# A change to a kernel

A Trainium2 kernel in raw Bass. Each change is traced through the code before it is run; then its result is given, and at the end why.

## The inputs

From the reference program:

~~~python
kernel_name = 'mk_adj_resnorm_d4_adj_r2_21c3e9'
~~~

The reference program's inputs, by name, type and shape:

~~~text
x: float32 [8192, 128]
adj: int32 [8192, 8192]
L0_gnn_a: float32 [256, 1]
L1_gnn_W_fc: float32 [128, 128]
L1_gnn_b_fc: float32 [128]
L1_gnn_w_att: float32 [256]
L1_gnn_b_att: float32 []
L2_gnn_W_w: float32 [128, 128]
L2_gnn_W_b: float32 [128]
L2_gnn_a: float32 [256, 1]
L3_gnn_W: float32 [128, 128]
L3_gnn_a: float32 [256, 1]
~~~

## The kernel

This version passes the check below. Parts that the changes do not touch are left out, as marked.

~~~python
from contextlib import ExitStack
import concourse.bass as bass
from concourse import mybir
P = 128
D = 128
TILES = 4
W = TILES * P
CHUNKS = 8
# ... lines 9 to 14 stand in the diff
AHEAD = 1
COMPARED = 2
SQUASHED = TILES - COMPARED
STEEP = 100.0
SLOPE = [0.01, None, 0.2, 0.2]
EPS = 1e-5
# ... lines 21 to 26 stand in the diff
AX = mybir.AxisListType
F32 = mybir.dt.float32
# ... lines 29 to 33 left out
class Chain:
    def __init__(self, engine, semaphore):
        self.engine, self.semaphore, self.at = engine, semaphore, 0
    def then(self, instruction):
        instruction.then_inc(self.semaphore, 1)
        self.at = self.at + 1
        self.engine.wait_ge(self.semaphore, self.at)
def gat4(nc, x, adj, a0, w1, b1, a1, w2, b2, a2, w3, a3, out):
    N = x.shape[0]
    NB = N // P
    S = NB // TILES
    PARTS = NB // PB
    NC = NB // 2
    TAIL = [6, 6, 6, 9]
    with ExitStack() as ctx:
        def sb(name, shape, dt, stack=ctx):
            return stack.enter_context(nc.sbuf_tensor(name, shape, dt))
        def sem(name):
            return ctx.enter_context(nc.semaphore(name))
        X = sb("X", [P, NB, D], F32)
        mask = sb("mask", [P, PARTS, TILES * PCOLS], U8)
        ident = sb("ident", [P, P], F32)
        ones = sb("ones", [P, P], F32)
        zeros = sb("zeros", [P, W], BF16)
        Wl = {1: sb("W1", [P, D], F32), 2: sb("W2", [P, D], F32), 3: sb("W3", [P, D], F32)}
# ... lines 59 to 61 left out
        bias_rows = {1: sb("bias1", [P, D], F32), 2: sb("bias2", [P, D], F32)}
# ... lines 63 to 74 left out
        tdiag = sb("tdiag", [P, P], F32)
        tmax = sb("tmax", [P, 1], F32)
        sbias = sb("sbias", [P, 1], F32)
        ccol = sb("ccol", [P, NB], F32)
        vcol = sb("vcol", [P, NB], F32)
        xsums = sb("xsums", [P, TILES, D], F32)
        xtot = sb("xtot", [P, 1], F32)
        xrows = sb("xrows", [P, P], F32)
        mean = sb("mean", [P, D], F32)
# ... lines 84 to 87 left out
        Z = sb("Z", [P, TILES, D], F32)
# ... lines 89 to 93 left out
        rstd = sb("rstd", [P, TILES], F32)
        shift = sb("shift", [P, TILES], F32)
# ... lines 96 to 104 stand in the diff
            bcols = sb("bcols", [P, P], F32, stack)
            adj_in = sb("adj_in", [P, TILES, PCOLS], I32, stack)
            bytes_in = sb("bytes_in", [P, TILES, PCOLS], U8, stack)
# ... lines 108 to 118 left out
        ps = ctx.enter_context(nc.psum_tensor("ps", [P, 8, 512], F32))
# ... lines 120 to 124 left out
        mask_saved = [sem(f"mask_saved{m}") for m in range(PARTS)]
        mask_loaded = [sem(f"mask_loaded{m}") for m in range(PARTS)]
# ... lines 127 to 129 left out
        half_made = sem("half_made")
# ... lines 131 to 134 left out
        arows_kept = sem("arows_kept")
        bias_scored = sem("bias_scored")
# ... lines 137 to 142 stand in the diff
        pair_made = sem("pair_made")
        pair_free = sem("pair_free")
# ... lines 145 to 162 left out
        tdiag_made = sem("tdiag_made")
        tparts_spread = sem("tparts_spread")
# ... lines 165 to 167 left out
        x_summed = sem("x_summed")
        xrows_made = sem("xrows_made")
        mean_summed = sem("mean_summed")
        mean_kept = sem("mean_kept")
        y_full_made = sem("y_full_made")
        y_raw_made = sem("y_raw_made")
# ... lines 174 to 179 stand in the diff
        w_made = sem("w_made")
        w_high_made = sem("w_high_made")
# ... lines 182 to 199 left out
        def sums0(slot):
            return ps[:, bass.ds(2 * slot, 2), :].rearrange("p k (t e) -> p (k t) e", t=2)
        def sumsT(slot):
# ... lines 203 to 209 stand in the diff
            return ps[:, mean_bank(l), 0:D] if l else ps[:, mean_bank(0), P:P + D]
        def mean_of(l):
            return ps[:, mean_bank(l), 0:D] if l else mean[:, :]
# ... lines 213 to 218 left out
        def w_sums(l, s):
            if l == 0:
                return ps[:, w_bank(s), :]
# ... lines 222 to 227 stand in the diff
            return (l - 1) * S + q
        block = ctx.enter_context(nc.Block())
        @block.sync
        def _(sp):
            def load_piece(s, m, t):
                g = s * PARTS + m
                if not (isinstance(g, int) and g == 0):
                    if t >= COMPARED:
                        if isinstance(g, int) and g == 1:
# ... lines 237 to 244 stand in the diff
                sp.dma_start(X[:, QB * xq * k:QB * xq * (k + 1), :].rearrange("p (c b) d -> p c (b d)", b=QB),
                             x_v[:, xq * k:xq * (k + 1), :]).then_inc(x_loaded[k], 16)
            for t in range(TILES):
                load_piece(0, 0, t)
            def superblock0(s, last):
                for m in range(PARTS):
                    for t in range(TILES):
                        if m + 1 < PARTS:
                            load_piece(s, m + 1, t)
                        elif not last:
                            load_piece(s + 1, 0, t)
                    sp.wait_ge(piece_kept, TILES * (s * PARTS + m + 1))
                    sp.sem_inc(sp_waited, 1)
                    sp.dma_start(scratch[s, m].bitcast(I32), words[:, m, :]).then_inc(mask_saved[m], 16)
# ... lines 259 to 262 left out
            def load_part(l, s, m):
                if l == 1 or (l == 2 and isinstance(s, int)):
                    sp.wait_ge(pair_made, ((l * S + s - 1) * PARTS + m + 1) * CHUNKS)
# ... lines 266 to 277 left out
        def _(pool):
            nc.gpsimd.memset(ident[:, :], 0.0).then_inc(ident_zeroed, 1)
# ... lines 280 to 283 left out
            pool.sem_inc(low_made, RING)
            def norm(l, s):
                pool.wait_ge(moments_made, 2 * (l * S + s + 1))
                nc.gpsimd.tensor_tensor(rstd[:, :], spread[:, :], power[:, :], ALU.pow).then_inc(rstd_made, 1)
                pool.wait_ge(rstd_made, l * S + s + 1)
                nc.gpsimd.tensor_tensor(shift[:, :], minus[:, :], rstd[:, :], ALU.mult).then_inc(norm_ready, 1)
            def low_w(n, columns):
                pool.wait_ge(w_high_made, n + 1)
                nc.gpsimd.tensor_tensor(w_low[:, columns], wcol[:, columns], w_high[:, columns].bitcast(F32),
                                        ALU.subtract).then_inc(w_low_made, 1)
            def add_new(l, s):
                n = l * S + s
                pool.wait_ge(x_new, n + 1)
                if not (isinstance(n, int) and n == 0):
# ... lines 298 to 304 stand in the diff
                pool.wait_ge(high_made, split_count(l, s, c + 1))
                nc.gpsimd.tensor_tensor(split_lo[:, c % RING, :], split[:, c % RING, :],
                                        split_hi[:, c % RING, :].bitcast(F32), ALU.subtract).then_inc(low_made, 1)
            def low_values(l, q):
                pool.wait_ge(y_high_made, y_count(l, q + 1))
                if l == 1:
                    b = slice(TILES * q, TILES * (q + 1))
                    nc.gpsimd.tensor_tensor(y1_r[:, b, 1, :], y1_raw[:, q % 2, :, :],
                                            y1_r[:, b, 0, :].bitcast(F32), ALU.subtract).then_inc(y_made, 1)
                else:
# ... lines 315 to 320 stand in the diff
                    if first and c % 2 == 1 and c // 2 + AHEAD < S:
                        low_values(l, c // 2 + AHEAD)
                    if c == 2 * CHUNKS - 1 and not first:
# ... lines 324 to 326 left out
            for l in range(LAYERS):
# ... lines 328 to 332 left out
                    for q in range(S if l == 1 else AHEAD):
                        low_values(l, q)
# ... lines 335 to 348 stand in the diff
                        add_new(l, s)
                else:
# ... lines 351 to 357 left out
        def _(act):
            act.sem_inc(x_kept, 16)
            act.dma_start(arows[0][:, :, :].rearrange("p h k -> p (h k)"),
                          a0.rearrange("(a k) -> a k", a=1).broadcast_to([P, 2 * D])).then_inc(scores_loaded, 16)
# ... lines 362 to 364 left out
            for l, w in ((1, w1), (2, w2), (3, w3)):
                act.dma_start(Wl[l][:, :], w).then_inc(consts_loaded, 16)
# ... lines 367 to 371 left out
            for l, w in ((1, w1), (2, w2), (3, w3)):
                act.dma_start(Wnat[l][:, 0:D], w[DL:D, :].broadcast_to([P, D])).then_inc(consts_loaded, 16)
# ... lines 374 to 383 stand in the diff
                if t == 0 and not (isinstance(s, int) and s == 0):
                    act.wait_ge(pair_made, ((s - 1) * PARTS + m + 1) * CHUNKS)
                    act.wait_ge(mask_saved[m], 16 * s)
                nc.scalar.activation(halves[:, m, t, :], ps[:, 4 + t, :].bitcast(U16), ACT.Copy)\
                    .then_inc(piece_kept, 1)
            def high_values(l, q):
# ... lines 390 to 398 left out
                    v = v.rearrange("p (c b) -> p c b", b=2)[:, :, 1]
                nc.scalar.activation(raw[:, q % 2, :, DL], v, ACT.Copy).then_inc(y_raw_made, 1)
# ... lines 401 to 407 stand in the diff
                    act.wait_ge(w_asked, s + 1)
                    act.sem_inc(act_waited, 1)
                    nc.scalar.activation(w, w, ACT.Exp, scale=1.0 - SLOPE[l]).then_inc(w_made, 1)
                    act.wait_ge(w_made, s + 1)
                    nc.scalar.activation(w_high[:, bass.ds(TILES * s, TILES)], w, ACT.Copy).then_inc(w_high_made, 1)
                if not (isinstance(n, int) and n == 0):
                    act.wait_ge(w_spread, n)
                act.sem_inc(act_waited, 1)
# ... lines 416 to 427 stand in the diff
                    act.wait_ge(pair_made, (s - 1) * NC)
                nc.scalar.activation(w_rows[:, bass.ds(s % 2, 1), :].rearrange("p a i -> p (a i)"),
                                     ps[:, w_bank(s), :], ACT.Copy).then_inc(w_kept, 1)
# ... lines 431 to 436 stand in the diff
                    if l:
                        nc.scalar.activation(wcol[:, :], wcol[:, :], ACT.Exp, scale=1.0 - SLOPE[l])\
                            .then_inc(w_made, 1)
                        act.wait_ge(w_made, S + l - 1)
                        nc.scalar.activation(w_high[:, :], wcol[:, :], ACT.Copy).then_inc(w_high_made, 1)
                nc.scalar.activation(vcol[:, :], vcol[:, :], ACT.Exp).then_inc(exps_made, 1)
                act.wait_ge(exps_made, l + 1)
# ... lines 444 to 459 stand in the diff
                for q in range(S if l == 1 else AHEAD):
                    high_values(l, q)
            def keep_sums(l, s):
                if l == 1:
                    act.wait_ge(pair_free, RING + (S + s + 1) * NC)
                else:
                    act.wait_ge(split_free, RING + split_count(l, s + 1, 0))
                nc.scalar.activation(aggr[:, :], sumsT(s % 2), ACT.Copy).then_inc(aggr_kept, 1)
# ... lines 468 to 470 left out
            def normalise(l, s):
                act.wait_ge(norm_ready, l * S + s + 1)
                if l < LAYERS - 1:
                    act.wait_ge(scored, (l + 1) * S + s)
                    if not (isinstance(s, int) and l * S + s == 0):
                        act.wait_ge(x_added, l * S + s)
                act.wait_ge(x_kept, 16 * (l * S + s + 1))
                for t in range(TILES):
                    last = nc.scalar.activation(Xnew[:, t, :], Z[:, t, :], ACT.Identity,
                                                bias=shift[:, t:t + 1], scale=rstd[:, t:t + 1])
                last.then_inc(x_new, 1)
                act.wait_ge(x_new, l * S + s + 1)
                if l < LAYERS - 1:
                    act.dma_start(X[:, bass.ds(TILES * s, TILES), :], Xnew[:, :, :]).then_inc(x_kept, 16)
# ... lines 485 to 510 stand in the diff
                if l == LAYERS - 1:
                    elu(s)
                normalise(l, s)
# ... lines 514 to 547 left out
                    tail(l, S - 1)
# ... lines 549 to 563 stand in the diff
                    last = pe.transpose(ps[:, 4 + t, c * P:(c + 1) * P],
                                        bytes32[:, t, c * P:(c + 1) * P], ident[:, :])
                last.then_inc(piece_turned, 1)
            pe.wait_ge(ident_made, 1)
            def make_constants():
                pe.wait_ge(consts_loaded, 16 * 12)
                pe.wait_ge(mean_kept, 1)
                for l in (1, 2, 3):
                    pe.transpose(ps[:, 2, 0:P], Wl[l][:, :], ident[:, :]).then_inc(w_turned, 1)
# ... lines 573 to 581 left out
                pe.matmul(ps[:, 2, 0:2], bcols[:, :], acol[2][:, :], start=True, stop=True)\
                    .then_inc(bias_scored, 1)
# ... lines 584 to 592 stand in the diff
                if l == 0 and not (isinstance(n, int) and n == 0):
                    pe.wait_ge(w_kept, n)
                if isinstance(n, int) and n == 0:
                    pe.wait_ge(ones_cast, 1)
                for part in range(2):
                    last = pe.matmul(w_sums(l, s), ones_r[:, :],
                                     w_diag[:, part, :, :].rearrange("p t i -> p (t i)"),
                                     start=part == 0, stop=part == 1)
# ... lines 601 to 633 stand in the diff
                    pe.wait_ge(y0_made, 2)
                    pe.wait_ge(w_kept, 1)
            def superblock0(s, slot, first, last):
# ... lines 637 to 656 stand in the diff
                        if m == 3 and c == 0 and not last:
                            pe.wait_ge(w_kept, s + 2)
                        if c < TILES and (not end or not last):
                            turn_piece(s if not end else s + 1, (m + 1) % PARTS, c)
                        if m == 2 and c == CHUNKS - 1 and not last:
                            pe.wait_ge(piece_kept, TILES * (s * PARTS + 3) + 1)
                            spread_w(0, s + 1)
                if first:
                    pe.wait_ge(arows_kept, 3)
                    pe.wait_ge(bias_kept, 1)
            def natural_sums(l, s):
# ... lines 668 to 670 left out
                for t in range(TILES):
                    last = pe.matmul(NAT[:, t, 0:VC], aggr[:, t * P:(t + 1) * P], Wnat[l][:, :],
                                     start=t % 2 == 0, stop=True, skip_group_check=True)
                last.then_inc(rows_summed, 1)
            def superblock(l, s, first, last):
                to = sumsT(s % 2)
                for c in range(NC):
# ... lines 678 to 682 left out
                    if l == 1:
                        pe.wait_ge(pair_made, (S + s) * NC + c + 1)
                        for b in range(2):
                            for part in range(2):
                                mm = pe.matmul(to, y1_r[:, 2 * c + b, part, :], bits_r[:, c % RING, b, :],
                                               start=opens and b + part == 0, stop=ends and b + part == 2,
                                               skip_group_check=True)
                        mm.then_inc(pair_free, 1)
                    else:
                        pe.wait_ge(full_made, split_count(l, s, c + 1))
                        pe.matmul(to, y_full[:, c, :], full[:, c % RING, :], start=opens, stop=False,
                                  skip_group_check=True).then_inc(full_free, 1)
                        if first and c % 2 == 0:
                            pe.wait_ge(y_made, y_count(l, c // 2 + 1))
                        high, low = split_hi[:, c % RING, :], split_lo[:, c % RING, :]
# ... lines 698 to 701 left out
                        pe.matmul(to, y_split_r[:, c, 0, :], low, start=False, stop=ends,
                                  skip_group_check=True).then_inc(split_free, 1)
# ... lines 704 to 725 left out
        def _(dve):
            chain = Chain(dve, vec_step)
            nc.vector.memset(ones[:, :], 1.0).then_inc(fills_made, 1)
            nc.vector.memset(zeros[:, :], 0.0).then_inc(fills_made, 1)
            nc.vector.memset(half[:, :], -0.5 * STEEP).then_inc(half_made, 1)
            dve.wait_ge(fills_made, 1)
            nc.vector.tensor_copy(ones_r[:, :], ones[:, :]).then_inc(ones_cast, 1)
            def compare_piece(s, m, t):
                g = s * PARTS + m
                dve.wait_ge(adj_loaded[t], 16 * (g + 1))
# ... lines 736 to 742 stand in the diff
                for h in which or ((0, 1) if l in HAS_S else (1,)):
                    last = nc.vector.scalar_tensor_tensor(
                        (G, Z)[h][:, t, :], rows, 1.0, arows[l][:, h, :], ALU.mult, ALU.mult,
                        accum_out=scores[:, bass.ds(TILES * s + t, 1), h])
                if t == TILES - 1:
                    last.then_inc(scored, 1)
# ... lines 749 to 763 left out
            def make_constants():
                step = Chain(dve, const_step)
# ... lines 766 to 770 left out
                for l in bias_rows:
                    nc.vector.scalar_tensor_tensor(Wnat[l][:, 0:D], bias_rows[l][:, :], ident[:, DL:D],
                                                   Wnat[l][:, 0:D], ALU.mult, ALU.add).then_inc(wnat_made, 1)
                for l in (1, 2, 3):
# ... lines 775 to 777 left out
                    nc.vector.tensor_copy(WT[:, :], ps[:, 2, 0:P]).then_inc(w_turn_kept, 1)
# ... lines 779 to 786 left out
                nc.vector.tensor_copy(bdot[:, :], ps[:, 2, 0:2]).then_inc(bias_kept, 1)
# ... lines 788 to 790 left out
            def between(l):
                dve.wait_ge(scored, (l + 1) * S)
                chain.then(nc.vector.tensor_reduce(tpart[:, :], scores[:, :, 1], AX.X, ALU.max))
                dve.wait_ge(ident_made, 1)
# ... lines 795 to 801 stand in the diff
                                                       ALU.mult, ALU.min))
                    if l == 2:
                        chain.then(nc.vector.tensor_tensor(sbias[:, :], tmax[:, :], beta[:, :], ALU.add))
# ... lines 805 to 808 left out
                nc.vector.tensor_scalar(vcol[:, :], tcol[:, :], KAPPA, None, ALU.subtract)\
                    .then_inc(exponents_made, 1)
# ... lines 811 to 826 stand in the diff
                if l > 1:
                    v = vcol[:, :].rearrange("p (c b) -> p c b", b=2)
                    nc.vector.tensor_copy(y_full[:, :, DL], v[:, :, 0])
                    nc.vector.tensor_tensor(y_full[:, :, 0:DL],
# ... lines 831 to 836 stand in the diff
                for b in range(2):
                    if l < 2:
                        to, made = (pair, bits_r)[l][:, ring, b, :], pair_made
                    elif b == 0:
                        dve.wait_ge(full_free, split_count(l, s, CHUNKS * m) + c + 1)
                        to, made = full[:, ring, :], full_made
                    else:
                        dve.wait_ge(low_made, split_count(l, s, CHUNKS * m) + c + 1)
                        to, made = split[:, ring, :], split_made
                    k = 2 * c + b
                    bits = quads[:, m, :, bass.ds(k // QB, 1), :, k % QB].rearrange("p t c i -> p t (c i)")
                    weights = to.rearrange("p (t i) -> p t i", t=TILES)
                    if l == 1:
                        done = nc.vector.tensor_copy(weights, bits)
                    else:
                        rows = w_rows[:, slot, :] if l == 0 else ps[:, 6 + slot, :]
                        done = nc.vector.scalar_tensor_tensor(
                            weights, rows.rearrange("p (t i) -> p t i", t=TILES),
                            ccol[:, bass.ds(PB * m + c * 2 + b, 1)], bits, ALU.max, ALU.mult)
                    if b or l > 1:
                        done.then_inc(made, 1)
            def tail(l, s, slot, base):
                chain.at = base
# ... lines 860 to 866 stand in the diff
                chain.then(nc.vector.tensor_tensor(den[:, :], got[:, :, D], flag[:, :], ALU.add))
                chain.then(nc.vector.reciprocal(rinv[:, :], den[:, :]))
                yield
                dve.wait_ge(mean_summed if l else mean_kept, l + 1)
# ... lines 871 to 902 left out
                dve.sem_inc(dve_waited, 1)
# ... lines 904 to 907 left out
                nc.vector.tensor_scalar(minus[:, :], mv[:, :, 0], -1.0, None, ALU.mult).then_inc(moments_made, 1)
            def superblock(l, s, slot, first, last, base):
                for m in range(PARTS):
# ... lines 911 to 918 left out
                    if l == 0 and first and m == 0:
                        constants = make_constants()
# ... lines 921 to 927 stand in the diff
                            score_s(s + 1, c)
# ... lines 929 to 969 left out
~~~

## The check

Each version is built for the chip and then run in the instruction-level simulator with its race detector on. The run must end, and the outputs must be finite and agree with the reference within bounds. A version can fail by a data race, a semaphore race, a deadlock, NaN or inf, wrong values, a read of memory that it has not written, or a refusal by the build. The simulator fills memory that was never written with NaN and refuses most reads of bytes that still belong to an earlier tile.

## Change 1, to the kernel above

~~~diff
--- before.py
+++ after.py
@@ -9,6 +9,8 @@
 PB = 2 * CHUNKS
 PCOLS = PB * P
 RING = 8
+RING0 = 4
+SLOTS0 = 2
 QB = 4
 QUADS = PB // QB
 LAYERS = 4
@@ -21,6 +23,7 @@
 KAPPA = 8.0
 CAP = 78.0
 VC = D + 1
+VP = D + 2
 DL = D - 1
 ALU = mybir.AluOpType
 ACT = mybir.ActivationFunctionType
@@ -96,9 +99,12 @@
         Xnew = sb("Xnew", [P, TILES, D], F32)
         aggr = sb("aggr", [P, W], F32)
         with ExitStack() as stack:
-            pair = sb("pair", [P, RING, 2, W], F32, stack)
+            pair = sb("pair", [P, RING0, 2, W], F32, stack)
+            high0 = sb("high0", [P, SLOTS0, W], F32R, stack)
+            low0 = sb("low0", [P, SLOTS0, W], F32R, stack)
             w_rows = sb("w_rows", [P, 2, W], F32, stack)
-            y = sb("y", [P, NB, VC], F32, stack)
+            y0 = sb("y0", [P, 3 * NB // 4, VC], F32, stack)
+            y0_r = sb("y0_r", [P, NB // 4, 2, VP], F32R, stack)
             arows[0] = sb("arows0", [P, 2, D], F32, stack)
             avec = sb("avec", [P, 2, P], F32, stack)
             WT = sb("WT", [P, D], F32, stack)
@@ -137,6 +143,9 @@
         wnat_made = sem("wnat_made")
         piece_compared = sem("piece_compared")
         piece_first = sem("piece_first")
+        piece_early = sem("piece_early")
+        high0_made = sem("high0_made")
+        low0_made = sem("low0_made")
         piece_squashed = sem("piece_squashed")
         piece_turned = sem("piece_turned")
         piece_kept = sem("piece_kept")
@@ -174,6 +183,8 @@
         y_high_made = sem("y_high_made")
         y0_made = sem("y0_made")
         y0_more = sem("y0_more")
+        y0_high = sem("y0_high")
+        y0_low = sem("y0_low")
         y_made = sem("y_made")
         s_scored = sem("s_scored")
         w_asked = sem("w_asked")
@@ -203,7 +214,8 @@
             return ps[:, bass.ds(slot, 1), :].rearrange("p k i -> p (k i)")
         NAT = ps[:, 2:4, :].rearrange("p k (t e) -> p (k t) e", t=2)
         X_SUM = ps[:, 3, 0:1]
-        T_SPREAD = ps[:, 5, 2 * P:3 * P]
+        def tparts(l):
+            return ps[:, 5 if l else 7, 2 * P:3 * P]
         def mean_bank(l):
             return 4 if l else 3
         def mean_sums(l):
@@ -222,6 +234,14 @@
             return ps[:, bass.ds(6 + s % 2, 1), :].rearrange("p a i -> p (a i)")
         def w_count(l, s):
             return s_before[l] + s
+        def is_split0(c, b):
+            return b == 1 and c % 2 == 1
+        def split0(m, c):
+            return m * QUADS + c // 2
+        def full0(m, k):
+            return 3 * (m * QUADS + k // QB) + k % QB
+        def split0_count(s, n):
+            return s * PARTS * QUADS + n
         def split_count(l, s, c):
             return ((l - 2) * S + s) * NC + c
         def y_count(l, q):
@@ -237,8 +257,10 @@
                             sp.wait_ge(piece_first, t - COMPARED + 1)
                         else:
                             sp.wait_ge(piece_squashed, (g - 2) * SQUASHED + t - COMPARED + 1)
+                    elif isinstance(g, int) and g == 1:
+                        sp.wait_ge(piece_early, t + 1)
                     else:
-                        sp.wait_ge(piece_compared, (g - 1) * COMPARED + t + 1)
+                        sp.wait_ge(piece_compared, (g - 2) * COMPARED + t + 1)
                 sp.dma_start(adj_in[:, t, :], adj_v[s, t, m]).then_inc(adj_loaded[t], 16)
             xq = NB // QB // 4
             for k in range(4):
@@ -298,7 +320,8 @@
                     pool.wait_ge(x_added, n)
                 nc.gpsimd.tensor_tensor(xsums[:, :, :], xsums[:, :, :], Xnew[:, :, :], ALU.add).then_inc(x_added, 1)
             def zero_sums(l):
-                pool.wait_ge(x_summed, l + 1)
+                if l:
+                    pool.wait_ge(x_summed, l)
                 nc.gpsimd.memset(xsums[:, :, :], 0.0).then_inc(xsums_zeroed, 1)
                 pool.wait_ge(xsums_zeroed, l + 1)
             def low_weights(l, s, c):
@@ -315,6 +338,21 @@
                     b = slice(2 * q, 2 * q + 2)
                     nc.gpsimd.tensor_tensor(y_split_r[:, b, 1, :], y_split_raw[:, q % 2, :, :],
                                             y_split_r[:, b, 0, :].bitcast(F32), ALU.subtract).then_inc(y_made, 1)
+            def low_weights0(s, m, j):
+                n = m * QUADS + j
+                pool.wait_ge(high0_made, split0_count(s, n + 1))
+                nc.gpsimd.tensor_tensor(low0[:, n % SLOTS0, :], pair[:, (2 * j + 1) % RING0, 1, :],
+                                        high0[:, n % SLOTS0, :].bitcast(F32), ALU.subtract).then_inc(low0_made, 1)
+            def superblock0(s, first, last):
+                for m in range(PARTS):
+                    for j in range(QUADS):
+                        low_weights0(s, m, j)
+                        if m == 0 and j == QUADS - 1 and not last:
+                            low_w(s + 1, bass.ds(TILES * (s + 1), TILES))
+                        if m == 1 and j == QUADS - 1 and not first:
+                            norm(0, s - 1)
+                        if m == 2 and j == 1 and not first:
+                            add_new(0, s - 1)
             def superblock(l, s, first):
                 for c in range(NC):
                     low_weights(l, s, c)
@@ -335,14 +373,12 @@
                 if l < LAYERS - 1:
                     zero_sums(l)
                 if l == 0:
-                    low_w(1, slice(TILES, 2 * TILES))
-                    with pool.Fori(0, S - 2) as s:
-                        low_w(s + 2, bass.ds(TILES * (s + 2), TILES))
-                        norm(l, s)
-                        add_new(l, s)
-                    for s in (S - 2, S - 1):
-                        norm(l, s)
-                        add_new(l, s)
+                    superblock0(0, True, False)
+                    with pool.Fori(1, S - 1) as s:
+                        superblock0(s, False, False)
+                    superblock0(S - 1, False, True)
+                    norm(l, S - 1)
+                    add_new(l, S - 1)
                 elif l == 1:
                     with pool.Fori(0, S) as s:
                         norm(l, s)
@@ -374,10 +410,11 @@
             def squash_piece(s, m, t):
                 g = s * PARTS + m
                 act.wait_ge(adj_loaded[t], 16 * (g + 1))
-                if not (isinstance(g, int) and g == 0):
+                early = isinstance(g, int) and g == 0
+                if not early:
                     act.wait_ge(piece_turned, TILES * (g - 1) + t + 1)
                 nc.scalar.activation(bytes_in[:, t, :], adj_in[:, t, :], ACT.Sigmoid, bias=half[:, :], scale=STEEP)\
-                    .then_inc(piece_squashed, 1)
+                    .then_inc(piece_early if early else piece_squashed, 1)
             def keep_piece(s, m, t):
                 n = (s * PARTS + m) * TILES + t
                 act.wait_ge(piece_turned, n + 1)
@@ -401,7 +438,7 @@
                 act.wait_ge(y_raw_made, y_count(l, q + 1))
                 to = y1_r[:, TILES * q:TILES * (q + 1), 0, :] if l == 1 else y_split_r[:, 2 * q:2 * q + 2, 0, :]
                 nc.scalar.activation(to, raw[:, q % 2, :, :], ACT.Copy).then_inc(y_high_made, 1)
-            def make_diag(l, s):
+            def high_diag(l, s):
                 n = w_count(l, s)
                 if l == 0:
                     w = wcol[:, bass.ds(TILES * s, TILES)]
@@ -416,12 +453,16 @@
                 for t in range(TILES):
                     nc.scalar.activation(w_diag[:, 0, t, :], ident[:, :], ACT.Identity,
                                          scale=wcol[:, bass.ds(TILES * s + t, 1)])
+            def low_diag(l, s):
                 act.wait_ge(w_low_made, s + 1 if l == 0 else S + l - 1)
                 act.sem_inc(act_waited, 1)
                 for t in range(TILES):
                     last = nc.scalar.activation(w_diag[:, 1, t, :], ident[:, :], ACT.Identity,
                                                 scale=w_low[:, bass.ds(TILES * s + t, 1)])
                 last.then_inc(diag_made, 1)
+            def make_diag(l, s):
+                high_diag(l, s)
+                low_diag(l, s)
             def keep_w(l, s):
                 act.wait_ge(w_spread, w_count(l, s) + 1)
                 if l == 0 and not (isinstance(s, int) and s < 2):
@@ -431,6 +472,12 @@
             def between(l):
                 if l:
                     act.wait_ge(x_kept, 16 * (l * S + 1))
+                else:
+                    act.wait_ge(half_made, 1)
+                    for t in range(COMPARED):
+                        squash_piece(0, 0, t)
+                    for t in range(COMPARED):
+                        keep_piece(0, 0, t)
                 act.wait_ge(exponents_made, l + 1)
                 if l != 1:
                     nc.scalar.activation(ccol[:, :], ccol[:, :], ACT.Exp)
@@ -444,16 +491,19 @@
                 if l in HAS_S:
                     make_diag(l, 0)
                 if l == 0:
-                    nc.scalar.activation(y[:, :, D], vcol[:, :], ACT.Copy).then_inc(y0_made, 1)
-                if l == 0:
-                    keep_w(l, 0)
-                if l == 0:
-                    act.wait_ge(half_made, 1)
-                    for t in range(TILES):
+                    for t in range(COMPARED, TILES):
                         keep_piece(0, 0, t)
-                if l == 0:
+                    keep_w(0, 0)
+                    v = vcol[:, :].rearrange("p (q b) -> p q b", b=QB)
+                    nc.scalar.activation(y0[:, :, D].rearrange("p (q b) -> p q b", b=QB - 1), v[:, :, 0:QB - 1],
+                                         ACT.Copy).then_inc(y0_made, 1)
+                    nc.scalar.activation(y0_r[:, :, 0, D:VP], v[:, :, QB - 1:QB].broadcast_to([P, NB // QB, VP - D]),
+                                         ACT.Copy)
+                    for j in range(QUADS):
+                        done = high_value0(0, j)
+                    done.then_inc(y0_high, 1)
                     act.wait_ge(mean_summed, 1)
-                    nc.scalar.activation(mean[:, :], mean_sums(0), ACT.Copy).then_inc(mean_kept, 1)
+                    nc.scalar.activation(mean[:, :], mean_sums(0), ACT.Copy, scale=1.0 / N).then_inc(mean_kept, 1)
                     for t in range(COMPARED, TILES):
                         squash_piece(0, 1, t)
                     return
@@ -485,26 +535,48 @@
                 else:
                     act.dma_start(out_v[s], Xnew[:, :, :].rearrange("p b d -> p (b d)"))\
                         .then_inc(x_kept, 16)
-            def values0(m):
-                for k in range(PB * m, PB * (m + 1)):
-                    done = nc.scalar.activation(y[:, k, 0:D], X[:, k, :], ACT.Identity, scale=vcol[:, k:k + 1])
-                done.then_inc(y0_more, 1)
+            def high_value0(m, j):
+                k = PB * m + QB * j + QB - 1
+                return nc.scalar.activation(y0_r[:, m * QUADS + j, 0, 0:D], X[:, k, :], ACT.Identity,
+                                            scale=vcol[:, k:k + 1])
+            def values0(m, j):
+                for b in range(QB - 1):
+                    k = PB * m + QB * j + b
+                    nc.scalar.activation(y0[:, full0(m, QB * j + b), 0:D], X[:, k, :], ACT.Identity,
+                                         scale=vcol[:, k:k + 1])
+                high_value0(m, j).then_inc(y0_more, 1)
+            def high_weights0(s, m, c):
+                n = split0(m, c)
+                act.wait_ge(pair_made, s * NC + CHUNKS * m + c + 1)
+                nc.scalar.activation(high0[:, n % SLOTS0, :], pair[:, c % RING0, 1, :], ACT.Copy)\
+                    .then_inc(high0_made, 1)
             def superblock0(s, first, last):
+                if first:
+                    high_weights0(s, 0, 1)
                 for m in range(PARTS):
-                    if first and m + 1 < PARTS:
-                        values0(m + 1)
-                    if m + 1 < PARTS or not last:
-                        for t in range(TILES):
-                            keep_piece(s if m + 1 < PARTS else s + 1, (m + 1) % PARTS, t)
-                    if m + 2 < PARTS or not last:
-                        for t in range(COMPARED, TILES):
+                    end = m == PARTS - 1
+                    for t in range(TILES):
+                        if t in (1, 3):
+                            high_weights0(s, m, t + 2)
+                        if not end or not last:
+                            keep_piece(s if not end else s + 1, (m + 1) % PARTS, t)
+                        if first and not end:
+                            values0(m + 1, t)
+                    for t in range(COMPARED, TILES):
+                        if t == TILES - 1:
+                            high_weights0(s, m, CHUNKS - 1)
+                        if m + 2 < PARTS or not last:
                             squash_piece(s if m + 2 < PARTS else s + 1, (m + 2) % PARTS, t)
-                    if m == 1 and not last:
-                        make_diag(0, s + 1)
+                    if m == 0 and not last:
+                        high_diag(0, s + 1)
+                    if not end or not last:
+                        high_weights0(s if not end else s + 1, (m + 1) % PARTS, 1)
+                    if m == 0 and not last:
+                        low_diag(0, s + 1)
+                    if m == 1 and not first:
+                        normalise(0, s - 1)
                     if m == 2 and not last:
                         keep_w(0, s + 1)
-                    if m == 1 and not first:
-                        normalise(0, s - 1)
             def tail(l, s):
                 if l:
                     keep_sums(l, s)
@@ -549,15 +621,17 @@
             act.wait_ge(x_kept, 16 * (LAYERS * S + 1))
         @block.tensor
         def _(pe):
-            pe.sem_inc(pair_free, RING)
+            pe.sem_inc(pair_free, RING0)
             def turn_piece(s, m, t):
                 g = s * PARTS + m
                 if t >= COMPARED and isinstance(g, int) and g == 0:
                     pe.wait_ge(piece_first, t - COMPARED + 1)
                 elif t >= COMPARED:
                     pe.wait_ge(piece_squashed, (g - 1) * SQUASHED + t - COMPARED + 1)
+                elif isinstance(g, int) and g == 0:
+                    pe.wait_ge(piece_early, t + 1)
                 else:
-                    pe.wait_ge(piece_compared, g * COMPARED + t + 1)
+                    pe.wait_ge(piece_compared, (g - 1) * COMPARED + t + 1)
                 if not (isinstance(g, int) and g == 0):
                     pe.wait_ge(piece_kept, (g - 1) * TILES + t + 1)
                 for c in range(QUADS):
@@ -584,9 +658,9 @@
             def sum_input(k):
                 pe.wait_ge(x_loaded[k], 16)
                 for b in range(PB * k, PB * (k + 1)):
-                    last = pe.matmul(X_SUM, X[:, b, :], ones[:, 0:1], start=b == 0, stop=b == NB - 1)
+                    last = pe.matmul(mean_sums(0), ones[:, :], X[:, b, :], start=b == 0, stop=b == NB - 1)
                 if k == PARTS - 1:
-                    last.then_inc(x_summed, 1)
+                    last.then_inc(mean_summed, 1)
             def spread_w(l, s):
                 n = w_count(l, s)
                 pe.wait_ge(diag_made, n + 1)
@@ -601,33 +675,34 @@
                 last.then_inc(w_spread, 1)
             def spread_tparts(l):
                 pe.wait_ge(tdiag_made, l + 1)
-                pe.matmul(T_SPREAD, ones[:, :], tdiag[:, :], start=True, stop=True).then_inc(tparts_spread, 1)
+                pe.matmul(tparts(l), ones[:, :], tdiag[:, :], start=True, stop=True).then_inc(tparts_spread, 1)
             def between(l):
                 if l == 0:
                     pe.wait_ge(fills_made, 2)
-                    sum_input(0)
-                    sum_input(1)
+                    for k in range(4):
+                        sum_input(k)
+                    for t in range(COMPARED):
+                        turn_piece(0, 0, t)
                     spread_tparts(0)
-                    sum_input(2)
+                    for t in range(COMPARED, TILES):
+                        turn_piece(0, 0, t)
                     spread_w(0, 0)
-                    sum_input(3)
-                    for t in range(TILES):
-                        turn_piece(0, 0, t)
                 else:
                     if l == 1:
                         pe.wait_ge(piece_kept, TILES * PARTS * S)
                     spread_tparts(l)
+                    if l == 1:
+                        pe.sem_inc(pair_free, RING - RING0)
                     pe.wait_ge(x_added, l * S)
                     for t in range(TILES):
                         last = pe.matmul(X_SUM, xsums[:, t, :], ones[:, 0:1], start=t == 0, stop=t == TILES - 1)
                     last.then_inc(x_summed, 1)
-                pe.wait_ge(xrows_made, l + 1)
-                of_mean = pe.matmul(mean_sums(l), xrows[:, :], Wl[l][:, :] if l else ident[:, :],
-                                    start=True, stop=l not in bias_rows)
-                if l in bias_rows:
-                    of_mean = pe.matmul(mean_sums(l), ident[:, :], bias_rows[l][:, :],
-                                        start=False, stop=True)
-                of_mean.then_inc(mean_summed, 1)
+                    pe.wait_ge(xrows_made, l)
+                    of_mean = pe.matmul(mean_sums(l), xrows[:, :], Wl[l][:, :], start=True, stop=l not in bias_rows)
+                    if l in bias_rows:
+                        of_mean = pe.matmul(mean_sums(l), ident[:, :], bias_rows[l][:, :],
+                                            start=False, stop=True)
+                    of_mean.then_inc(mean_summed, 1)
                 if l > 1:
                     spread_w(l, 0)
                 if l == 0:
@@ -637,20 +712,36 @@
                 if not (isinstance(s, int) and s < 2):
                     pe.wait_ge(scored, S + s - 1)
                 for k in range(2):
-                    pe.matmul(sums0(slot)[:, 2 * k:2 * k + 2, 0:VC], zeros[:, 0:P], zeros[:, 0:2 * VC],
+                    pe.matmul(sums0(slot)[:, 2 * k:2 * k + 2, 0:VP], zeros[:, 0:P], zeros[:, 0:2 * VP],
                               start=True, stop=False, skip_group_check=True)
                 constants = make_constants() if first else None
                 for m in range(PARTS):
                     end = m == PARTS - 1
                     if first and m:
-                        pe.wait_ge(y0_more, m)
+                        pe.wait_ge(y0_more, QUADS * m)
                     for c in range(CHUNKS):
                         pe.wait_ge(pair_made, s * NC + CHUNKS * m + c + 1)
+                        closes = end and c == CHUNKS - 1
                         for b in range(2):
-                            for t in range(TILES):
-                                mm = pe.matmul(sums0(slot)[:, t, 0:VC], pair[:, c % RING, b, t * P:(t + 1) * P],
-                                               y[:, PB * m + 2 * c + b, :], start=False,
-                                               stop=end and c == CHUNKS - 1 and b == 1, skip_group_check=True)
+                            if is_split0(c, b):
+                                n = split0(m, c)
+                                high, low = high0[:, n % SLOTS0, :], low0[:, n % SLOTS0, :]
+                                if first and c == 1:
+                                    pe.wait_ge(y0_low, m + 1)
+                                pe.wait_ge(high0_made, split0_count(s, n + 1))
+                                for t in range(TILES):
+                                    for part in range(2):
+                                        pe.matmul(sums0(slot)[:, t, 0:VP], high[:, t * P:(t + 1) * P],
+                                                  y0_r[:, n, part, :], start=False, stop=False, skip_group_check=True)
+                                pe.wait_ge(low0_made, split0_count(s, n + 1))
+                                for t in range(TILES):
+                                    mm = pe.matmul(sums0(slot)[:, t, 0:VP], low[:, t * P:(t + 1) * P],
+                                                   y0_r[:, n, 0, :], start=False, stop=closes, skip_group_check=True)
+                            else:
+                                for t in range(TILES):
+                                    mm = pe.matmul(sums0(slot)[:, t, 0:VC], pair[:, c % RING0, b, t * P:(t + 1) * P],
+                                                   y0[:, full0(m, 2 * c + b), :], start=False, stop=False,
+                                                   skip_group_check=True)
                         mm.then_inc(pair_free, 1)
                         if first and CHUNKS * m + c in (4, 10, 16, 22):
                             next(constants, None)
@@ -736,7 +827,7 @@
                 if not (isinstance(g, int) and g == 0):
                     dve.wait_ge(piece_turned, (g - 1) * TILES + t + 1)
                 nc.vector.tensor_scalar(bytes_in[:, t, :], adj_in[:, t, :], 0.0, None, ALU.is_gt)\
-                    .then_inc(piece_compared if t < COMPARED else piece_first, 1)
+                    .then_inc(piece_first if isinstance(g, int) and g == 0 else piece_compared, 1)
             def score_rows(l, s, t, rows, which=None):
                 if t == 0 and not (isinstance(s, int) and s == 0 and l == 0):
                     dve.wait_ge(scored, l * S + s)
@@ -795,7 +886,7 @@
                 nc.vector.tensor_scalar(tdiag[:, :], ident[:, :], tpart[:, 0:1], None, ALU.mult)\
                     .then_inc(tdiag_made, 1)
                 dve.wait_ge(tparts_spread, l + 1)
-                chain.then(nc.vector.tensor_reduce(tmax[:, :], T_SPREAD, AX.X, ALU.max))
+                chain.then(nc.vector.tensor_reduce(tmax[:, :], tparts(l), AX.X, ALU.max))
                 chain.then(nc.vector.tensor_scalar(tcol[:, :], scores[:, :, 1], tmax[:, 0:1], None, ALU.subtract))
                 if l != 1:
                     chain.then(nc.vector.tensor_scalar(ccol[:, :], tcol[:, :], -(1.0 - SLOPE[l]), CAP,
@@ -811,16 +902,19 @@
                 if l == 0:
                     for t in range(TILES):
                         score_s(0, t)
+                    for t in range(COMPARED, TILES):
+                        compare_piece(0, 0, t)
                     dve.wait_ge(exps_made, 1)
-                    nc.vector.tensor_tensor(y[:, 0:PB, 0:D], X[:, 0:PB, :],
-                                            vcol[:, 0:PB].rearrange("p (q a) -> p q a", a=1).broadcast_to([P, PB, D]),
-                                            ALU.mult).then_inc(y0_made, 1)
-                    for t in range(TILES):
-                        compare_piece(0, 0, t)
-                dve.wait_ge(x_summed, l + 1)
+                    k, f = slice(0, PB), slice(0, 3 * QUADS)
+                    nc.vector.tensor_tensor(
+                        y0[:, f, 0:D].rearrange("p (q b) d -> p q b d", b=QB - 1),
+                        X[:, k, :].rearrange("p (q b) d -> p q b d", b=QB)[:, :, 0:QB - 1, :],
+                        vcol[:, k].rearrange("p (q b a) -> p q b a", b=QB, a=1)[:, :, 0:QB - 1, :]
+                        .broadcast_to([P, QUADS, QB - 1, D]), ALU.mult).then_inc(y0_made, 1)
+                    return
+                dve.wait_ge(x_summed, l)
                 chain.then(nc.vector.tensor_copy(xtot[:, :], X_SUM))
-                if l:
-                    dve.wait_ge(mean_summed, l)
+                dve.wait_ge(mean_summed, l)
                 nc.vector.tensor_scalar(xrows[:, :], ones[:, :], xtot[:, 0:1], 1.0 / N, ALU.mult, ALU.mult)\
                     .then_inc(xrows_made, 1)
                 dve.wait_ge(exps_made, l + 1)
@@ -831,6 +925,20 @@
                                             X[:, :, :].rearrange("p (c b) d -> p c b d", b=2)[:, :, 0, 0:DL],
                                             v[:, :, 0:1].broadcast_to([P, NC, DL]), ALU.mult)\
                         .then_inc(y_full_made, 1)
+            def low_values0(m):
+                if m:
+                    dve.wait_ge(y0_more, QUADS * m)
+                else:
+                    dve.wait_ge(y0_high, 1)
+                    nc.vector.tensor_tensor(y0_r[:, :, 1, D:VP],
+                                            vcol[:, :].rearrange("p (q b) -> p q b", b=QB)[:, :, QB - 1:QB]
+                                            .broadcast_to([P, NB // QB, VP - D]),
+                                            y0_r[:, :, 0, D:VP].bitcast(F32), ALU.subtract)
+                for j in range(QUADS):
+                    k, n = PB * m + QB * j + QB - 1, m * QUADS + j
+                    done = nc.vector.scalar_tensor_tensor(y0_r[:, n, 1, 0:D], X[:, k, :], vcol[:, k:k + 1],
+                                                          y0_r[:, n, 0, 0:D].bitcast(F32), ALU.mult, ALU.subtract)
+                done.then_inc(y0_low, 1)
             def step(l, s, slot, m, c, ring):
                 if l < 2:
                     dve.wait_ge(pair_free, (l * S + s) * NC + CHUNKS * m + c + 1)
@@ -860,7 +968,7 @@
                 old = X[:, bass.ds(TILES * s, TILES), :]
                 got = natural(l, slot)
                 if l == 0:
-                    dve.wait_ge(pair_free, RING + (s + 1) * NC)
+                    dve.wait_ge(pair_free, RING0 + (s + 1) * NC)
                 else:
                     dve.wait_ge(rows_summed, (l - 1) * S + s + 1)
                 chain.then(nc.vector.tensor_scalar(flag[:, :], got[:, :, D], 0.0, None, ALU.is_equal))
@@ -921,7 +1029,11 @@
                     for c in range(CHUNKS):
                         if l == 0 and c < COMPARED and (m + 1 < PARTS or not last):
                             compare_piece(s if m + 1 < PARTS else s + 1, (m + 1) % PARTS, c)
-                        step(l, s, slot, m, c, c % RING)
+                        step(l, s, slot, m, c, c % (RING if l else RING0))
+                        if l == 0 and first and m == 0 and c == 1:
+                            low_values0(0)
+                        if l == 0 and first and m + 1 < PARTS and c == CHUNKS - 1:
+                            low_values0(m + 1)
                         if l == 0 and first and CHUNKS * m + c in (8, 14, 20, 26):
                             next(constants, None)
                         if l == 0 and m == 0 and c < TILES and not last:
~~~

### Trace

1. The diff, in order.
- Constants `RING0 = 4`, `SLOTS0 = 2`, `VP = 130`.
- Layer 0 SBUF: `pair` drops to 4 slots, `high0`/`low0` are new, and `y` splits into `y0` and `y0_r`.
- New semaphores `piece_early`, `high0_made`, `low0_made`, `y0_high`, `y0_low`. T_SPREAD becomes `tparts(l)`, in bank 7 for layer 0.
- Index helpers. SP waits for pieces 1 and later.
- Pool: `zero_sums`, `low_weights0`, and a new layer 0 schedule for `low_w`, `norm`, `add_new`.
- ACT: early squash, split diagonal, `high_value0`, `values0`, `high_weights0`, and a mean scale of 1/N.
- PE: `pair_free` start, `turn_piece` waits, direct mean, reordered `between(0)`, split matmuls.
- DVE: piece semaphores, first values, `low_values0`, ring index, tail wait.

2. Sizes. `PB` is 16. Conditions on m up to 3 together with `end` indicate PARTS 4, so NB = 64, S = 16, NC = 32, QUADS = 4. Old bytes per partition: pair 32768 + y 33024 = 65792. New: 16384 + 4096 + 4096 + 24768 + 16640 = 65984. Growth is 192 bytes; the full total cannot be formed.

3. Indices. For k = 2c+b, `is_split0` means k % 4 = 3. `full0` sends the other three of each quad to rows 3q, 3q+1, 3q+2, at most 47 of 48. `split0` reaches 15 of 16. The ACT column write views 48 rows as 16 by 3, matching `v[:, :, 0:QB - 1]`. Every y row has a writer under its index.

4. Does the four-slot `pair` hold? DVE waits `pair_free` >= 32s + 8m + c + 1, with 4 credits given. Chunk 4 needs 5, so chunk 0 freed; chunk 31 needs chunk 27 freed. On an odd chunk PE increments only after the low matmuls, which wait for `low0_made`, which follows `high0_made`. ACT and Pool have therefore read slot b=1 before the chunk is freed. Pool's index (2j+1) % 4 gives 1, 3, 1, 3, equal to c % 4. Closed.

5. Can ACT overwrite `high0[n % 2]` while in use? It waits only on `pair_made`. Split n lives in chunk 2n+1; making that chunk required 2n-2 chunks freed, that is 0 to 2n-3. Split n-2 is chunk 2n-3, the last of those. PE is done with both high and low, and Pool's read preceded PE's low matmuls. For n = 2, chunk 5 needs chunk 1 freed. Across superblocks 16 splits keep parity. `low0` follows through `high0_made`. Closed.

6. Piece semaphores. Piece 0: tiles 0, 1 by ACT on `piece_early`; tiles 2, 3 by DVE on `piece_first`. From g = 1, `piece_compared` counts 2(g-1)+t+1, as `turn_piece` waits. A load of g = 2 overwrites piece 1 and waits for 2*0+t+1. A load of g = 1 waits for `piece_early` or `piece_first`. Each counter has one producer engine. Closed.

7. PSUM in `between(0)`. The mean is 64 matmuls in bank 3, columns 128 to 255, with all-ones stationary, so each partition holds the column sums; ACT scales by 1/N. Tiles 0, 1 turn into banks 4, 5, then `tparts(0)` goes to bank 7. Can tile 3's transpose hit bank 7 under DVE's max read? `turn_piece(0, 0, 3)` waits `piece_first` 2, from a DVE compare issued after the `chain.then` of that read had waited for completion. Closed; the old bank 5 would have met tile 1.

8. `spread_w(0, 0)` now follows the transposes. `w_bank` is left out. The old order wrote it and then transposed into banks 4 to 7 with no `w_kept` wait, while the X sum stayed open in bank 3; a passing kernel thus points to a bank below 3. PE still waits `w_kept` 1 before superblock 0 zeroes banks 0, 1.

9. Operands. `sums0` tiles are 256 columns apart, so 130 columns fit, and the zeroing matmul reads 260 of 512. `high0`, `low0` and both `y0_r` parts are written as F32R by ACT, Pool and DVE. The product is high*(yh+yl) + low*yh. Column 129 is zeroed and never read. Pool touches SBUF only. DVE's first multiply has three free dimensions per operand.

10. Are y values ready? PE waits `y0_made` 2, one increment from ACT and one from DVE. At chunk 1 of each m it waits `y0_low` m+1. For m = 0, DVE waits `y0_high`, which follows columns 128, 129 and the four ACT values. For m > 0, ACT increments `y0_more` four times, and PE and DVE both wait 4m. Extra columns of part 1 are written in `low_values0(0)`. Closed.

11. Does the ACT order lock? In block m: keep 0, high 3, keep 1, keep 2, high 5, keep 3, squash 2, high 7, squash 3, then next block's high 1. Turn t follows chunk t. Chunk 1 needs the high made in the previous block, chunk 3 needs high 3, issued after keep 0. High 5 needs chunk 1 freed. Next high 1 is chunk 9, needing chunks 0 to 5 freed, and high 5 precedes it. `low_diag` waits Pool's `low_w`, after split 3, whose high 7 precedes. `high_diag` waits `w_asked` s+2, from DVE's `score_s` at m = 0. `keep_w` follows PE's spread at m = 2, chunk 7, which has high 7. No cycle.

12. Constants: DVE resumes at 8, 14, 20, 26 and PE at 4, 10, 16, 22. DVE step 14 needs 11 chunks freed, that is through 10, and PE increments chunk 10 before `next(constants, None)`. The gap of 4 equals RING0. Closed.

13. New coupling: Pool waits `moments_made` at the end of m = 1 and ACT normalises there. Until then PE stops at chunk 17, which lacks its low part, and DVE can make chunks only to 20. The tail's pacing on DVE is left out. In the old code ACT also stopped there, withholding part 3's mask, needed at chunk 24. The limit is tighter, but no printed line shows the moments arriving later. `add_new` after split (2,1) needs `x_new`, issued before high (2,3). No cycle there.

14. Layer handover. PE adds 4 to `pair_free` after `spread_tparts(1)`, whose `tdiag_made` 2 follows all scoring and hence the last tail. No layer 0 wait is open, and credits become 8, matching `RING + (S + s + 1) * NC`. `x_summed` and `xrows_made` lose layer 0 and their waits become l; `mean_summed` still reaches l+1. Pool's low_w count covers superblocks 1 to 15. Closed.

15. Weighing. No printed line yields a fault. The riskiest new access is the `high0` overwrite guarded only by `pair_made`, closed by DVE's `pair_free` wait with RING0. The remaining doubt is the unseen tail pacing against Pool's norm, which would be a hang. The forecast is a pass.

Verdict before the run: it passes the check (chance of passing: 75 in 100).

### Result

The version passed the check. It also gave the right result on a Trainium2 chip.

## Why change 1 passed

A near version failed with a data race:

~~~text
PsumBankConflict: PSUM bank conflict (core 0): Activation READ(ps) and the earlier PE WRITE(ps) both use PSUM bank 5, partitions 0-31, and nothing orders them: the earlier instruction is PE instruction #73 and engine Activation is only synchronized with PE instructions through #72.
Prior Instruction I-3320 :  PE Matmult wait:S[tdiag_made]>=1 out=[dt.float32@ps_set+2816:[[4096, 128], [1, 128]]] in=[dt.float32@tdiag_set:[[128, 128], [1, 128]], dt.float32@ones_set:[[128, 128], [1, 128]]] start_tensor_calc=True stop_tensor_calc=True tile_size=(128, 128) tile_position=(0, 0)  update:S[tparts_spread]++1
[cut]
~~~

From that version to this one:

~~~diff
--- before.py
+++ after.py
@@ -215,5 +215,6 @@
         NAT = ps[:, 2:4, :].rearrange("p k (t e) -> p (k t) e", t=2)
         X_SUM = ps[:, 3, 0:1]
-        T_SPREAD = ps[:, 5, 2 * P:3 * P]
+        def tparts(l):
+            return ps[:, 5 if l else 7, 2 * P:3 * P]
         def mean_bank(l):
             return 4 if l else 3
@@ -675,5 +676,5 @@
             def spread_tparts(l):
                 pe.wait_ge(tdiag_made, l + 1)
-                pe.matmul(T_SPREAD, ones[:, :], tdiag[:, :], start=True, stop=True).then_inc(tparts_spread, 1)
+                pe.matmul(tparts(l), ones[:, :], tdiag[:, :], start=True, stop=True).then_inc(tparts_spread, 1)
             def between(l):
                 if l == 0:
@@ -886,5 +887,5 @@
                     .then_inc(tdiag_made, 1)
                 dve.wait_ge(tparts_spread, l + 1)
-                chain.then(nc.vector.tensor_reduce(tmax[:, :], T_SPREAD, AX.X, ALU.max))
+                chain.then(nc.vector.tensor_reduce(tmax[:, :], tparts(l), AX.X, ALU.max))
                 chain.then(nc.vector.tensor_scalar(tcol[:, :], scores[:, :, 1], tmax[:, 0:1], None, ALU.subtract))
                 if l != 1:
~~~

PE now turns tiles 0 and 1 into banks 4 and 5 before `spread_tparts(0)`. ACT reads them in `keep_piece(0, 0, t)` after `piece_turned` 1 and 2, and neither increment covers the later spread matmul.

The near version kept `T_SPREAD = ps[:, 5, 2 * P:3 * P]`. Its message shows the matmul at `ps_set+2816`, which is 5*512 + 256, against an Activation read of bank 5 synchronised only through PE #72, one instruction short. That read is likely tile 1's copy, since the ACT instruction is not printed.

`ps[:, 5 if l else 7, 2 * P:3 * P]` moves the layer 0 spread to bank 7. Tile 3 uses that bank, but its transposes wait `piece_first` 2. DVE issues those compares only after `chain.then` has waited for the `tmax` read. ACT's copy of tile 3 needs `piece_turned` 4.

For layer 1, bank 5 is safe after `pe.wait_ge(piece_kept, TILES * PARTS * S)`. In the kernel before the change, the spread preceded every transpose and the compares followed the read.

The deciding rule is in the message, and the Trainium skill's PSUM page agrees: two engines may not meet in one bank and quadrant, disjoint columns included. The near version on a chip: not run.

The trace in hindsight. The forecast was right. Step 7 decided it: it placed the layer 0 spread in bank 7, ordered tile 3 behind the `tmax` read, and said "the old bank 5 would have met tile 1", which the near message supports. Step 8 inferred `w_bank` from a left-out body, and step 13 left the tail's pacing open. The pass settles that the doubt about `norm` gives no hang in the tested run; it does not reveal the unseen bank.

To carry over. When PE work is reordered so that a small matmul follows transposes, check its bank, not its columns, against copies that another engine may still be making. Check also that the next writer of the newly chosen bank waits for the result's reader.
